# A change to a kernel

A Trainium2 kernel in raw Bass. Each change is traced through the code before it is run; then its result is given, and at the end why.

## The inputs

From the reference program:

~~~python
kernel_name = 'mk_xattn_ffn_d1_seqx_r4_7d5f06'
~~~

The reference program's inputs, by name, type and shape:

~~~text
x: float32 [32, 256, 256]
ctx_1024: float32 [32, 256, 256]
mask_BxS2_bf0: bool [32, 256]
L0_xattn_Wq: float32 [256, 1024]
L0_xattn_Wk: float32 [256, 1024]
L0_xattn_Wv: float32 [256, 1024]
L0_xattn_Wo: float32 [1024, 256]
L0_xattn_bo: float32 [256]
L0_ffn_router_w: float32 [32, 256]
L0_ffn_router_b: float32 [32]
L0_ffn_weights1: float32 [32, 256, 64]
L0_ffn_bias1: float32 [32, 64]
L0_ffn_weights2: float32 [32, 64, 256]
L0_ffn_bias2: float32 [32, 256]
~~~

## The kernel

This version passes the check below. Parts that the changes do not touch are left out, as marked.

~~~python
import numpy as np
import concourse.bass as bass
import concourse.mybir as mybir
F32 = mybir.dt.float32
F32R = mybir.dt.float32r
BF16 = mybir.dt.bfloat16
I32 = mybir.dt.int32
U32 = mybir.dt.uint32
U8 = mybir.dt.uint8
ALU = mybir.AluOpType
ACT = mybir.ActivationFunctionType
AX = mybir.AxisListType
B, N, D, H, DH = 32, 256, 256, 16, 64
INNER = H * DH
E, FH = 32, 64
PAIRS = H // 2
STEPS = B * PAIRS
TOK = B * N
PAGES = (TOK - (E - 1) + 127) // 128 + (E - 1)
ROW = 260
C_MEAN, C_RSTD, C_ID, C_EXP = 256, 257, 258, 259
GRP = 5
NRT, NFW, NFX, NFO = 4, 12, 4, 8
NFH = 3
NGRP = PAGES // GRP
WCOL = 128 + 256 + 1
FLT_MAX = float(np.finfo(np.float32).max)
EPS = 1e-5
ITEMS = [("xT", 0), ("v", 2), ("cT", 0), ("v", 3), ("x2T", 0), ("lg", 0), ("v", 0), ("v", 1)]
AHEAD = 3
SLOTS = 4
NXR = 3
FIRST, LAST = -13, STEPS + 20
def items_of(i):
    row, k = i // PAIRS, i % PAIRS
    out = []
    if 0 <= i + AHEAD < STEPS:
        out.append(("qk", (i + AHEAD) // PAIRS, (i + AHEAD) % PAIRS))
    kind, idx = ITEMS[k]
    out.append((kind, row - 2 if kind in ("x2T", "lg") else row if kind == "v" and idx >= 2 else row + 1, idx))
    return [it for it in out if 0 <= it[1] < B]
def attention_ffn_kernel(nc, x, ctx, mask, wq, wk, wv, wo, bo, rwt, rb, fw, out):
    from contextlib import ExitStack
# ... lines 44 to 46 left out
    order = [it for i in range(FIRST, LAST) for it in items_of(i)]
    seq = {it: n for n, it in enumerate(order)}
    with ExitStack() as c:
        def sb(name, shape, dt=F32):
            return c.enter_context(nc.sbuf_tensor(name, shape, dt))
        def sem(name):
            return c.enter_context(nc.semaphore(name))
        pages = nc.dram_tensor("pages", [PAGES * 128, ROW], F32, kind="Internal").ap()
        pages_g = pages.rearrange("(g p) c -> p g c", p=128)
        W = {n: (sb(n + "h", [128, 2, INNER], F32R), sb(n + "l", [128, 2, INNER], F32R)) for n in ("q", "k", "v")}
        WO = (sb("woh", [128, PAIRS, D], F32R), sb("wol", [128, PAIRS, D], F32R))
        RWT = sb("rwt", [128, 2, E])
        RB = sb("rb", [128, 2, E])
        BO = sb("bo", [128, 2, D])
        ident = sb("ident", [128, 128])
        tri = sb("tri", [128, 128], BF16)
        ones = sb("ones", [128, 128], BF16)
        iota = sb("iota", [128, E])
        iota_i = sb("iotai", [128, E], I32)
        mhalf = sb("mhalf", [128, 2])
        onesf = sb("onesf", [128, E])
        pre = sb("pre", [128, ROW])
        X = sb("x", [128, 2, 2, D])
        CT = sb("ct", [128, 2, 2, D])
        XBO = sb("xbo", [128, 2, 2, D])
        XH = sb("xh", [128, 2, D])
        XT = (sb("xth", [128, 2, 2, N], F32R), sb("xtl", [128, 2, 2, N], F32R))
        CTT = (sb("ctth", [128, 2, 2, N], F32R), sb("cttl", [128, 2, 2, N], F32R))
        QK = sb("qk", [128, SLOTS, 4, N], F32R)
        QK2 = sb("qk2", [128, SLOTS, 2, 2, N], F32R)
        V = sb("v", [128, 2, 2, INNER])
        PBT = sb("pbt", [128, 2, 2, 2, 386])
        PB, PT = PBT[:, 0, :, :, :], PBT[:, 1, :, :, :]
        OT = (sb("oth", [128, 2, N], F32R), sb("otl", [128, 2, N], F32R))
        MK = sb("mk", [128, 2, N], U8)
        MF = sb("mf", [128, N])
        MN = sb("mn", [128, N])
        M = sb("m", [128, 2, 384])
        DG = sb("dg", [128, 2, 128])
        dgr = sb("dgr", [128, 1])
        dg4 = sb("dg4", [128, 2, 2])
        st1, mv1, ve1, rs1 = sb("st1", [128, 2, 6]), sb("mv1", [128, 2, 2]), sb("ve1", [128, 2]), sb("rs1", [128, 2])
        st2, ve2 = sb("st2", [128, 2, 6]), sb("ve2", [128, 2])
        nm, sm, rc = (sb(n, [128, 2, 4]) for n in ("nm", "sm", "rc"))
        sd = sb("sd", [128, 2, 2])
        XR = sb("xr", [128, NXR, 2, ROW])
        XX = sb("xx", [128, 2, 2, D])
        XH2, X2T = XX[:, 0, :, :], XX[:, 1, :, :]
        LG = sb("lg", [128, 2, E])
# ... lines 96 to 98 left out
        OH = sb("oh", [128, 2, E], BF16)
        RK = sb("rk", [128, 2, E])
# ... lines 101 to 114 left out
        xx_flat = XX[:, :, :, :].rearrange("p a t d -> p (a t d)")
        def parts(a, n, count, at=0):
            return [a[:, at + j * n:at + (j + 1) * n] for j in range(count)]
        RT = [a.rearrange("p (g c) -> p g c", g=GRP) for a in parts(v_flat, GRP * ROW, 3) + parts(pbt_flat, GRP * ROW, 1)]
        FW = parts(pbt_flat, WCOL, 4, GRP * ROW) + parts(ct_flat, WCOL, 2) + parts(xbo_flat, WCOL, 2) + parts(xr_flat, WCOL, 4)
        FX = parts(xx_flat, D, 4)
        FXT, FHT = parts(x_flat, D, 2), parts(x_flat, 128, NFH, 2 * D)
        FO = [MF[:, :], MN[:, :], DG[:, :, :].rearrange("p j n -> p (j n)")] + parts(M[:, :, :].rearrange("p j n -> p (j n)"), D, 3) + parts(XH[:, :, :].rearrange("p t d -> p (t d)"), D, 2)
        PIECES = [("q", 0), ("k", 0), ("v", 0), ("q", 1), ("k", 1), ("v", 1), ("o", 0)]
        STG = [v_flat[:, 0:1024], v_flat[:, 1024:2048], pbt_flat[:, 0:1024], pbt_flat[:, 1024:2048], pbt_flat[:, 2048:3072],
               xx_flat[:, :], v_flat[:, 2048:4096]]
        def piece(k, part):
            n, half = PIECES[k]
            if n == "o":
                return STG[k].rearrange("p (c n) -> p c n", c=PAIRS), WO[part][:, :, :]
            return STG[k].rearrange("p (c n) -> p c n", c=2), W[n][part][:, :, half * 512:half * 512 + 512]
        PS = c.enter_context(nc.psum_tensor("ps", [128, 8, 512], F32))
        B_S, B_PT, B_O, B_WO, B_IT = 0, 2, 4, 5, 6
        RKP = PS[:, B_O, 320:320 + 3 * E]
        l_w = [sem(f"l_w{k}") for k in range(len(PIECES))]
        l_qk = [sem(f"l_qk{j}") for j in range(SLOTS)]
        l_c = [sem(f"l_c{j}") for j in range(5)]
        l_x, l_ct, l_mk = ([sem(f"{n}{j}") for j in range(2)] for n in ("l_x", "l_ct", "l_mk"))
        l_pre = [sem(f"l_pre{j}") for j in range(NGRP)]
        p_s, p_it, p_pt, p_pv, p_wo, p_rk = (sem(n) for n in ("p_s", "p_it", "p_pt", "p_pv", "p_wo", "p_rk"))
        a_w, a_ex, a_pt, a_oh, a_xt, a_ct, a_qk, a_v, a_x2t = (
            sem(n) for n in ("a_w", "a_ex", "a_pt", "a_oh", "a_xt", "a_ct", "a_qk", "a_v", "a_x2t"))
        (v_c, v_w, v_mx, v_rc, v_pn, v_ol, v_xt, v_ct, v_st, v_xh, v_dg, v_x2, v_s2, v_xh2, v_lg, v_oh, v_cn, v_sc, v_ad, v_t, v_ql, v_fx, v_m8, v_mi, v_ex) = (
            sem(n) for n in ("v_c", "v_w", "v_mx", "v_rc", "v_pn", "v_ol", "v_xt", "v_ct", "v_st", "v_xh", "v_dg", "v_x2", "v_s2", "v_xh2",
                             "v_lg", "v_oh", "v_cn", "v_sc", "v_ad", "v_t", "v_ql", "v_fx", "v_m8", "v_mi", "v_ex"))
        g_c, g_rs, g_xb, g_m, g_r2, g_id, g_nd, g_a, g_t = (
            sem(n) for n in ("g_c", "g_rs", "g_xb", "g_m", "g_r2", "g_id", "g_nd", "g_a", "g_t"))
        g_sc = [[sem(f"g_sc{j}{t}") for t in range(2)] for j in range(NXR)]
        f_rt = [sem(f"f_rt{j}") for j in range(NRT)]
        f_w = [sem(f"f_w{j}") for j in range(NFW)]
        f_o = [sem(f"f_o{j}") for j in range(NFO)]
        fv_x, fp_t, fa_t, fp_h, fa_h, fp_y, fv_o, fv_1 = (
            sem(n) for n in ("fv_x", "fp_t", "fa_t", "fp_h", "fa_h", "fp_y", "fv_o", "fv_1"))
        def waiter(eng):
            seen = {}
            def need(s, n):
                if n > seen.get(s.name, 0):
                    seen[s.name] = n
                    eng.wait_ge(s, n)
            return need
        def evacuated(n):
            if n < 0:
                return []
            kind, b, idx = order[n]
            return {"xT": [(a_xt, b + 1), (v_xt, b + 1)], "cT": [(a_ct, b + 1), (v_ct, b + 1)],
                    "qk": [(a_qk, PAIRS * b + idx + 1), (v_ql, PAIRS * b + idx + 1)], "v": [(a_v, 4 * b + idx + 1)],
                    "x2T": [(a_x2t, b + 1)], "lg": [(v_lg, b + 1)]}[kind]
        def bank_of(it):
            return B_IT + seq[it] % 2
        def jobs(i, k):
            b, r = divmod(i - k, PAIRS)
            return b if r == 0 and 0 <= b < B else None
        SPLITS = {-5: (0, 1), -3: (2,), -2: (3, 4), -1: (5, 6)}
        K_ST1, K_RS1, K_XH = -12, -10, -9
        K_LOAD, K_M, K_DG, K_XB = -17, -6, -4, -3
        K_X2, K_RS2, K_XH2, K_LG, K_RK, K_PG, K_SCAN, K_ADDR = 11, 13, 19, 21, 24, 25, 26, 27
        block = c.enter_context(nc.Block())
        @block.sync
        def _(sp):
            need = waiter(sp)
            def load(b):
                j = b % 2
                if b >= 2:
                    need(v_xh, 2 * (b - 1))
                    need(g_xb, b - 1)
                sp.dma_start(X[:, j, :, :], x_v[b]).then_inc(l_x[j], 16)
                if b >= 2:
                    need(p_it, seq[("cT", b - 2, 0)] + 1)
                sp.dma_start(CT[:, j, :, :], c_v[b]).then_inc(l_ct[j], 16)
                if b >= 2:
                    need(g_m, 4 * (b - 1))
                sp.dma_start(MK[:, j, :], mask[b].partition_broadcast(128)).then_inc(l_mk[j], 16)
            def spread(i):
                j = i % SLOTS
                need(v_ql, i + 1)
                need(p_s, 2 * (i - SLOTS + 1))
                for h in range(2):
                    own, other = slice(64 * h, 64 * h + 64), slice(64 - 64 * h, 128 - 64 * h)
                    sp.dma_start(QK2[own, j, h, :, :].bitcast(F32), QK[own, j, 0:2, :].bitcast(F32)).then_inc(l_qk[j], 16)
                    sp.dma_start(QK2[other, j, h, :, :].bitcast(F32), QK[own, j, 0:4:3, :].bitcast(F32)).then_inc(l_qk[j], 16)
            def weights(k):
                n, half = PIECES[k]
                src = {"q": wq, "k": wk, "v": wv, "o": wo}[n].rearrange("(c p) n -> p c n", p=128)
                sp.dma_start(piece(k, 0)[0], src if n == "o" else src[:, :, half * 512:half * 512 + 512]).then_inc(l_w[k], 16)
            load(0)
            for k in range(len(PIECES)):
                weights(k)
            load(1)
            sp.dma_start(BO[:, 0, :], bo.partition_broadcast(128)).then_inc(l_c[0], 16)
            sp.dma_start(BO[:, 1, :], bo.partition_broadcast(128)).then_inc(l_c[1], 16)
            sp.dma_start(RWT[:, :, :], rwt.rearrange("(c p) e -> p c e", p=128)).then_inc(l_c[2], 16)
            sp.dma_start(RB[:, 0, :], rb.partition_broadcast(128)).then_inc(l_c[3], 16)
            sp.dma_start(RB[:, 1, :], rb.partition_broadcast(128)).then_inc(l_c[4], 16)
            need(g_c, 2)
            for i in range(FIRST, LAST):
                if 0 <= i + AHEAD < STEPS:
                    spread(i + AHEAD)
                b = jobs(i, K_LOAD)
                if b is not None and b >= 2:
                    load(b)
                if 0 <= i < NGRP:
                    sp.dma_start(pages_g[:, GRP * i:GRP * i + GRP, :],
                                 pre[:, :].unsqueeze(1).to_broadcast([128, GRP, ROW])).then_inc(l_pre[i], 16)
            for j in range(NXR):
# ... lines 224 to 226 left out
            def rows(g):
                if g >= NRT:
                    j0 = GRP * (g - NRT + 1)
                    need(fv_o, j0)
                    for j in range(max(j0 - NFO, 0), j0):
                        need(f_o[j % NFO], 16 * (j // NFO + 1))
                sp.dma_start(RT[g % NRT], pages_g[:, GRP * g:GRP * g + GRP, :]).then_inc(f_rt[g % NRT], 16)
            rows(0)
            rows(1)
            for j in range(PAGES):
# ... lines 237 to 239 left out
                need(f_rt[g % NRT], 16 * (g // NRT + 1))
                e = sp.value_load(RT[g % NRT][0:1, j % GRP, C_EXP:C_EXP + 1].bitcast(I32), min_val=0, max_val=E - 1)
                need(fp_y, j - NFW + 1)
                need(fa_h, j - NFW + 1)
                sp.dma_start(FW[j % NFW], fw[bass.ds(e, 1), :, :]).then_inc(f_w[j % NFW], 16)
            for j in range(NFO):
                need(f_o[j], 16 * len(range(j, PAGES, NFO)))
        @block.tensor
        def _(pe):
            need = waiter(pe)
            need(g_c, 12)
            def product(dst, stat, mov, first, last):
                (sh, sl), (mh, ml) = stat, mov
                pe.matmul(dst, sh, mh, start=first, stop=False)
                pe.matmul(dst, sh, ml, start=False, stop=False)
                return pe.matmul(dst, sl, mh, start=False, stop=last)
            def item(it):
# ... lines 257 to 262 left out
                if kind in ("xT", "cT"):
# ... lines 264 to 269 left out
                    for ch in range(2):
                        for t in range(2):
                            ins = pe.transpose(bank[:, ch * 256 + t * 128:ch * 256 + t * 128 + 128],
                                               src[:, t, ch * 128:ch * 128 + 128], ident[:, :])
                elif kind == "qk":
                    need(v_w, 2 if idx < 4 else 5)
                    need(v_xt, b + 1)
                    need(v_ct, b + 1)
                    for s, (w, a) in enumerate((("q", XT), ("k", CTT))):
                        for ch in range(2):
                            ins = product(bank[:, s * N:s * N + N],
                                          [t[:, ch, idx * 128:idx * 128 + 128] for t in W[w]],
                                          [t[:, j, ch, :] for t in a], ch == 0, ch == 1)
                elif kind == "v":
# ... lines 284 to 286 left out
                    for ch in range(2):
                        ins = product(bank, [a[:, j, ch, t * 128:t * 128 + 128] for a in CTT],
                                      [w[:, ch, half * 512:half * 512 + 512] for w in W["v"]], ch == 0, ch == 1)
                elif kind == "x2T":
                    need(v_xh2, 2 * (b + 1))
                    for ch in range(2):
                        for t in range(2):
                            ins = pe.transpose(bank[:, ch * 256 + t * 128:ch * 256 + t * 128 + 128],
                                               XH2[:, t, ch * 128:ch * 128 + 128], ident[:, :])
                elif kind == "lg":
                    need(l_c[2], 16)
                    need(a_x2t, b + 1)
                    for t in range(2):
                        for ch in range(2):
                            ins = pe.matmul(bank[:, t * E:t * E + E], X2T[:, ch, t * 128:t * 128 + 128], RWT[:, ch, :],
                                            start=ch == 0, stop=ch == 1)
                ins.then_inc(p_it, 1)
            def scores(i):
                j = i % SLOTS
                need(l_qk[j], 64 * (i // SLOTS + 1))
                need(v_mx, 4 * i)
                for qb in range(2):
                    q, n = slice(qb * 128, qb * 128 + 128), 128 + 128 * qb
                    for h in range(2):
                        pe.matmul(PS[:, B_S + h, qb * 128:qb * 128 + n], QK2[:, j, h, 0, q], QK2[:, j, h, 1, 0:n], start=True, stop=False)
                    for h in range(2):
                        r = slice(64 * h, 64 * h + 64)
                        ins = pe.matmul(PS[:, B_S + h, qb * 128:qb * 128 + n], QK[r, j, 2, q], QK[r, j, 1, 0:n], start=False, stop=True)
                        if qb == 1:
                            ins.then_inc(p_s, 1)
            def transposes(i):
                for h in range(2):
                    need(v_pn, 4 * i + 3 + h)
                    need(a_pt, 2 * (i - 1) + h + 1)
                    for k in range(3):
                        ins = pe.transpose(PS[:, B_PT + h, k * 128 + k // 2:k * 128 + k // 2 + 128],
                                           PB[:, i % 2, h, k * 128:k * 128 + 128], ident[:, :])
                    ins.then_inc(p_pt, 1)
            def ranks_of(b):
                i = min(PAIRS * b + K_RK - 2, STEPS)
                need(v_oh, 2 * (b + 1))
                need(a_oh, i)
                need(v_ol, i)
                pe.matmul(RKP[:, 0:E], tri[:, :], OH[:, 0, :], start=True, stop=True)
                pe.matmul(RKP[:, E:2 * E], tri[:, :], OH[:, 1, :], start=True, stop=False)
                pe.matmul(RKP[:, E:2 * E], ones[:, :], OH[:, 0, :], start=False, stop=True)
                pe.matmul(RKP[:, 2 * E:3 * E], ones[:, :], OH[:, 0, :], start=True, stop=False)
                pe.matmul(RKP[:, 2 * E:3 * E], ones[:, :], OH[:, 1, :], start=False, stop=True).then_inc(p_rk, 1)
            def values(i):
                b, p = divmod(i, PAIRS)
# ... lines 337 to 343 left out
                for k in range(2):
                    for h in range(2):
                        col = (2 * p + h) * 64
                        ins = pe.matmul(PS[64 * h:64 * h + 64, B_O, 128 * k:N + 1], V[:, j, k, col:col + 64],
                                        PT[:, i % 2, h, 257 * k:257 + 129 * k], start=k == 0, stop=k == 1)
                ins.then_inc(p_pv, 1)
            def project(i):
                b, p = divmod(i, PAIRS)
# ... lines 352 to 356 left out
                for t in range(2):
                    (oh, ol), (wh, wl) = [a[:, i % 2, t * 128:t * 128 + 128] for a in OT], [w[:, p, :] for w in WO]
                    dst = PS[:, B_WO, t * D:t * D + D]
                    pe.matmul(dst, oh, wh, start=p == 0 and t == 0, stop=False, skip_group_check=True)
                    pe.matmul(dst, oh, wl, start=False, stop=False, skip_group_check=True)
                    ins = pe.matmul(dst, ol, wh, start=False, stop=p == PAIRS - 1, skip_group_check=True)
                ins.then_inc(p_wo, 1)
            for i in range(FIRST, LAST):
                its = items_of(i)
# ... lines 366 to 380 left out
            def f_transposes(j):
                need(fv_x, j + 1)
                if j < 2:
                    need(v_mx, 4 * STEPS)
                need(fa_t, j - 1)
                for ch in range(2):
                    ins = pe.transpose(PS[:, j % 2, ch * 128:ch * 128 + 128], FX[j % NFX][:, ch * 128:ch * 128 + 128], ident[:, :])
                ins.then_inc(fp_t, 1)
            def f_hidden(j):
                need(fa_t, j + 1)
                need(f_w[j % NFW], 16 * (j // NFW + 1))
                need(fa_h, j - NFH + 1)
                for ch in range(2):
                    ins = pe.matmul(PS[0:FH, (2, 3, 6)[j % NFH], 0:128], FW[j % NFW][:, ch * FH:ch * FH + FH], FXT[j % 2][:, ch * 128:ch * 128 + 128],
                                    start=ch == 0, stop=ch == 1)
                ins.then_inc(fp_h, 1)
            def f_out(j):
                need(fa_h, j + 1)
                need(fv_o, j - 2)
                pe.matmul(PS[:, (4, 5, 7)[j % 3], 0:D], FHT[j % NFH][0:FH + 1, :], FW[j % NFW][0:FH + 1, 128:128 + D],
                          start=True, stop=True).then_inc(fp_y, 1)
            need(a_pt, 2 * STEPS)
            need(a_oh, STEPS)
# ... lines 404 to 414 left out
        def _(act):
            need = waiter(act)
            def split(k):
                need(l_w[k], 16)
                src, hi = piece(k, 0)
                act.copy(hi, src).then_inc(a_w, 1)
            def evacuate(it):
                kind, b, idx = it
                if kind == "lg":
                    return
                j = b % 2
                bank = PS[:, bank_of(it), :]
                need(p_it, seq[it] + 1)
                if kind == "xT":
                    act.copy(XT[0][:, j, :, :].rearrange("p c n -> p (c n)"), bank).then_inc(a_xt, 1)
                elif kind == "cT":
                    act.copy(CTT[0][:, j, :, :].rearrange("p c n -> p (c n)"), bank).then_inc(a_ct, 1)
                elif kind == "qk":
                    i = PAIRS * b + idx
                    need(p_s, 2 * (i - SLOTS + 1))
                    act.copy(QK[:, i % SLOTS, 0:2, :].rearrange("p s n -> p (s n)"), bank).then_inc(a_qk, 1)
                elif kind == "v":
                    need(v_w, 2 if b == 0 else 7)
                    t, half = idx % 2, idx // 2
                    act.copy(V[:, j, t, half * 512:half * 512 + 512], bank).then_inc(a_v, 1)
                else:
                    act.copy(X2T[:, :, :].rearrange("p c n -> p (c n)"), bank).then_inc(a_x2t, 1)
            for i in range(FIRST, LAST):
                its = items_of(i)
                for k in SPLITS.get(i, ()):
                    split(k)
                if 0 <= i - 3 < STEPS:
                    k = i - 3
                    need(v_fx, k + 1)
                    need(p_wo, k - 1)
                    act.copy(OT[0][:, k % 2, :], PS[:, B_O, 0:N]).then_inc(a_oh, 1)
                if 0 <= i < STEPS:
                    for h in range(2):
                        for qb in range(2):
                            q = 2 * h + qb
                            need(v_mx, 4 * i + q + 1)
                            need(v_rc, 3 * (i - 1))
                            buf = PB[:, i % 2, h, qb * 128:128 + 256 * qb]
                            act.activation(buf, buf, ACT.Exp, bias=nm[:, i % 2, q:q + 1], scale=-1.0,
                                           accum_out=sm[:, i % 2, q:q + 1]).then_inc(a_ex, 1)
                if 0 <= i - 1 < STEPS:
                    k = i - 1
                    for h in range(2):
                        need(p_pt, 2 * k + h + 1)
                        need(p_pv, k - 1)
                        need(v_w, 5)
                        act.copy(PT[:, k % 2, h, 0:385], PS[:, B_PT + h, 0:385]).then_inc(a_pt, 1)
                for it in its:
                    evacuate(it)
            def f_relu(j):
                need(fp_h, j + 1)
                need(fp_y, j - NFH + 1)
                act.activation(FHT[j % NFH][0:FH, :], PS[0:FH, (2, 3, 6)[j % NFH], 0:128], ACT.Relu,
                               bias=FW[j % NFW][0:FH, WCOL - 1:WCOL], scale=1.0).then_inc(fa_h, 1)
            def f_xt(j):
                need(fp_t, j + 1)
                need(fp_h, j - 1)
                act.copy(FXT[j % 2], PS[:, j % 2, 0:D]).then_inc(fa_t, 1)
            need(p_it, len(order))
            need(fv_1, NFH)
# ... lines 480 to 485 left out
        def _(dve):
            need = waiter(dve)
            at = [0]
            def chain(ins):
                at[0] += 1
                ins.then_inc(v_t, 1)
                need(v_t, at[0])
            dve.memset(ones[:, :], 1.0).then_inc(v_c, 1)
            dve.memset(cnt[:, :, :], 0.0).then_inc(v_c, 1)
            dve.memset(incl[:, :], 0.0).then_inc(v_c, 1)
            dve.memset(PS[:, B_PT:B_PT + 2, 256:257], 0.0).then_inc(v_c, 1)
            def split(k):
                need(a_w, k + 1)
                src, hi = piece(k, 0)
                dve.tensor_tensor(piece(k, 1)[1], src, hi.bitcast(F32), ALU.subtract).then_inc(v_w, 1)
            def qk_low(it):
                i = PAIRS * it[1] + it[2]
                need(a_qk, i + 1)
                dve.tensor_tensor(QK[:, i % SLOTS, 2:4, :].rearrange("p s n -> p (s n)"), PS[:, bank_of(it), :],
                                  QK[:, i % SLOTS, 0:2, :].rearrange("p s n -> p (s n)").bitcast(F32), ALU.subtract).then_inc(v_ql, 1)
            def low(it):
                kind, b, _i = it
                hi, lo, a, v = [t[:, b % 2, :, :] for t in (XT if kind == "xT" else CTT)] + ([a_xt, v_xt] if kind == "xT" else [a_ct, v_ct])
                need(a, b + 1)
                dve.tensor_tensor(lo.rearrange("p c n -> p (c n)"), PS[:, bank_of(it), :],
                                  hi.rearrange("p c n -> p (c n)").bitcast(F32), ALU.subtract).then_inc(v, 1)
            def stats1(b, t):
                need(l_x[b % 2], 16 * (b // 2 + 1))
                need(g_rs, 2 * b)
                need(v_st, 4 * b)
                need(v_xh, 2 * b)
                dve.bn_stats(st1[:, t, :], X[:, b % 2, t, :]).then_inc(v_st, 1)
            def moments1(b):
                for t in range(2):
                    need(v_st, 4 * b + t + 1)
                    dve.bn_aggr(mv1[:, t, :], st1[:, t, :]).then_inc(v_st, 1)
            def norm1(b):
                need(g_rs, 2 * (b + 1))
                need(v_st, 4 * (b + 1))
                if b >= 1:
                    need(p_it, seq[("xT", b - 1, 0)] + 1)
                for t in range(2):
                    dve.tensor_scalar(XH[:, t, :], X[:, b % 2, t, :], mv1[:, t, 0:1], rs1[:, t:t + 1],
                                      ALU.subtract, ALU.mult).then_inc(v_xh, 1)
            def degenerate(b):
                j = b % 2
                need(g_m, 4 * (b + 1))
                need(v_dg, 3 * b)
                need(v_fx, PAIRS * (b - 1))
                need(v_rc, 3 * PAIRS * (b - 1))
                dve.tensor_tensor_scan(DG[:, j, :], MF[:, 0:128], MF[:, 0:128], 1.0, ALU.mult, ALU.min).then_inc(v_dg, 1)
                dve.tensor_reduce(dgr[:, :], M[:, j, 0:128], AX.X, ALU.max).then_inc(v_dg, 1)
                need(v_dg, 3 * b + 2)
                dve.tensor_scalar(dg4[:, j, :], dgr[:, 0:1].to_broadcast([128, 2]),
                                  -FLT_MAX, float(N - 128), ALU.is_equal, ALU.mult).then_inc(v_dg, 1)
            def masked(i):
                b = i // PAIRS
                need(g_m, 4 * (b + 1))
                need(v_w, 5)
                for h in range(2):
                    need(p_s, 2 * i + h + 1)
                    need(p_pt, 2 * (i - 2) + h + 1)
                    need(a_ex, 4 * (i - 1))
                    for qb in range(2):
                        s = slice(qb * 128, 128 + 256 * qb)
                        q = 2 * h + qb
                        dve.tensor_tensor_reduce(out=PB[:, i % 2, h, s], in0=PS[:, B_S + h, s], in1=M[:, b % 2, s], scale=-0.125,
                                                 scalar=FLT_MAX, op0=ALU.add, op1=ALU.min,
                                                 accum_out=nm[:, i % 2, q:q + 1]).then_inc(v_mx, 1)
            def normalise(i):
                b, j = i // PAIRS, i % 2
                need(a_ex, 4 * i + 4)
                need(v_dg, 3 * (b + 1))
                need(v_pn, 4 * (i - 1))
                sums, recs = (t[:, j, :].rearrange("p (h q) -> p h q", q=2) for t in (sm, rc))
                dve.tensor_tensor(sd[:, j, :], sums[:, :, 0], dg4[:, b % 2, :], ALU.add).then_inc(v_rc, 1)
                dve.reciprocal(recs[:, :, 1], sums[:, :, 1]).then_inc(v_rc, 1)
                need(v_rc, 3 * i + 1)
                dve.reciprocal(recs[:, :, 0], sd[:, j, :]).then_inc(v_rc, 1)
                for n, q in enumerate((1, 3, 0, 2)):
                    need(v_rc, 3 * i + (2 if n < 2 else 3))
                    h, qb = q // 2, q % 2
                    buf = PB[:, j, h, qb * 128:128 + 256 * qb]
                    dve.tensor_scalar(buf, buf, rc[:, j, q:q + 1], None, ALU.mult).then_inc(v_pn, 1)
            def mean_rows(k):
                need(p_pv, k + 1)
                need(v_dg, 3 * (k // PAIRS + 1))
                dve.scalar_tensor_tensor(PS[:, B_O, 0:128], DG[:, k // PAIRS % 2, :], PS[:, B_O, N:N + 1], PS[:, B_O, 0:128],
                                         ALU.mult, ALU.add).then_inc(v_fx, 1)
            def o_low(k):
                need(a_oh, k + 1)
                dve.tensor_tensor(OT[1][:, k % 2, :], PS[:, B_O, 0:N], OT[0][:, k % 2, :].bitcast(F32), ALU.subtract).then_inc(v_ol, 1)
            def residual(b):
                j = b % NXR
                need(p_wo, PAIRS * (b + 1))
                need(g_xb, b + 1)
                for t in range(2):
                    need(g_sc[j][t], 16 * (b // NXR))
                dve.tensor_tensor(XR[:, j, :, 0:D], PS[:, B_WO, :].rearrange("p (t d) -> p t d", t=2), XBO[:, b % 2, :, :],
                                  ALU.add).then_inc(v_x2, 1)
            def stats2(b, t):
                need(v_x2, b + 1)
                need(v_s2, 4 * b)
                dve.bn_stats(st2[:, t, :], XR[:, b % NXR, t, 0:D]).then_inc(v_s2, 1)
            def moments2(b):
                for t in range(2):
                    need(v_s2, 4 * b + t + 1)
                    dve.bn_aggr(XR[:, b % NXR, t, C_MEAN:C_RSTD + 1], st2[:, t, :]).then_inc(v_s2, 1)
            def norm2(b):
                j = b % NXR
                need(g_r2, 2 * (b + 1))
                need(v_s2, 4 * (b + 1))
                if b >= 1:
                    need(p_it, seq[("x2T", b - 1, 0)] + 1)
                for t in range(2):
                    dve.tensor_scalar(XH2[:, t, :], XR[:, j, t, 0:D], XR[:, j, t, C_MEAN:C_MEAN + 1], XR[:, j, t, C_RSTD:C_RSTD + 1],
                                      ALU.subtract, ALU.mult).then_inc(v_xh2, 1)
            def logits(b):
                it = ("lg", b, 0)
                need(p_it, seq[it] + 1)
                need(l_c[3], 16)
                need(l_c[4], 16)
                need(v_mi, 2 * b)
                dve.tensor_tensor(LG[:, :, :], PS[:, bank_of(it), 0:2 * E].rearrange("p (t e) -> p t e", t=2), RB[:, :, :],
                                  ALU.add).then_inc(v_lg, 1)
            def greatest(b):
                need(v_lg, b + 1)
                for t in range(2):
                    dve.max(mx8[:, t, :], LG[:, t, :]).then_inc(v_m8, 1)
            def expert(b):
                need(v_m8, 2 * (b + 1))
                need(v_ex, 2 * b)
                for t in range(2):
                    dve.max_index(ix8[:, t, :], mx8[:, t, :], LG[:, t, :]).then_inc(v_mi, 1)
            def expert_out(b):
                need(v_mi, 2 * (b + 1))
                need(v_oh, 2 * b)
                dve.tensor_copy(ixf[:, :], ix8[:, :, 0]).then_inc(v_ex, 1)
                dve.tensor_copy(XR[:, b % NXR, :, C_EXP].bitcast(I32), ix8[:, :, 0]).then_inc(v_ex, 1)
            def one_hot(b):
                need(v_ex, 2 * (b + 1))
                need(v_ad, b)
                need(p_rk, b)
                for t in range(2):
                    dve.tensor_scalar(OH[:, t, :], iota[:, :], ixf[:, t:t + 1], None, ALU.is_equal).then_inc(v_oh, 1)
            def ranks(b):
                need(p_rk, b + 1)
                need(p_pv, min(PAIRS * b + K_RK - 1, STEPS))
                need(g_a, b)
                need(v_cn, 2 * b)
                old, new = cnt[:, b % 2, :], cnt[:, (b + 1) % 2, :]
                dve.tensor_tensor(RK[:, :, :], RKP[:, 0:2 * E].rearrange("p (t e) -> p t e", t=2),
                                  old.unsqueeze(1).to_broadcast([128, 2, E]), ALU.add).then_inc(v_cn, 1)
                dve.tensor_tensor(new, RKP[:, 2 * E:3 * E], old, ALU.add).then_inc(v_cn, 1)
                need(v_cn, 2 * b + 2)
            def scan(b):
                need(g_nd, b + 1)
                need(g_a, b)
                need(v_sc, 2 * b)
                dve.tensor_copy(pages_n[:, :], incl[:, E - 1:E]).then_inc(v_sc, 1)
                need(v_sc, 2 * b + 1)
                dve.tensor_tensor_scan(incl[:, :], onesf[:, :], need_t[:, :], pages_n[:, 0:1], ALU.mult, ALU.add).then_inc(v_sc, 1)
            def addresses(b):
                need(g_a, b + 1)
# ... lines 650 to 652 left out
                for t in range(2):
                    ins = dve.tensor_tensor_reduce(out=pg_s[:, t, :], in0=OH[:, t, :], in1=pg_a[:, t, :], scale=1.0, scalar=0.0,
                                                   op0=ALU.mult, op1=ALU.add, accum_out=adr[:, t:t + 1])
                    at[0] += 1
                    ins.then_inc(v_t, 1)
                need(v_t, at[0])
                dve.tensor_copy(adri[:, :], adr[:, :]).then_inc(v_ad, 1)
# ... lines 660 to 662 left out
            FIRSTLY = ((K_PG, ranks),)
            EARLY = ((K_ST1 + 2, moments1), (K_XH, norm1), (K_DG, degenerate),
                     (K_X2, residual), (K_X2 + 2, moments2), (K_XH2, norm2), (K_LG + 1, greatest), (K_LG + 2, expert_out),
                     (K_SCAN, scan), (K_ADDR, addresses))
            LATE = ((K_ST1, lambda b: stats1(b, 0)), (K_ST1 + 1, lambda b: stats1(b, 1)),
                    (K_X2, lambda b: stats2(b, 0)), (K_X2 + 1, lambda b: stats2(b, 1)),
                    (K_LG, logits), (K_LG + 1, expert), (K_LG + 2, one_hot))
            def run_jobs(i, todo):
                for k, job in todo:
                    b = jobs(i, k)
                    if b is not None:
                        job(b)
# ... lines 675 to 697 left out
            def f_norm(j):
                g = j // GRP
                need(f_rt[g % NRT], 16 * (g // NRT + 1))
                need(fp_t, j - NFX + 1)
                r = RT[g % NRT][:, j % GRP, :]
                dve.tensor_scalar(FX[j % NFX], r[:, 0:D], r[:, C_MEAN:C_MEAN + 1], r[:, C_RSTD:C_RSTD + 1],
                                  ALU.subtract, ALU.mult).then_inc(fv_x, 1)
            def f_final(j):
                need(fp_y, j + 1)
                need(f_o[j % NFO], 16 * (j // NFO))
                dve.scalar_tensor_tensor(FO[j % NFO], PS[:, (4, 5, 7)[j % 3], 0:D], 0.0, RT[j // GRP % NRT][:, j % GRP, 0:D],
                                         ALU.max, ALU.add).then_inc(fv_o, 1)
            need(p_pv, STEPS)
            for k in range(NFH):
# ... lines 712 to 718 left out
        def _(gp):
            need = waiter(gp)
            at = [0]
            def chain(ins):
                at[0] += 1
                ins.then_inc(g_t, 1)
                need(g_t, at[0])
            done = [0]
            def const(ins):
                done[0] += 1
                ins.then_inc(g_c, 1)
                need(g_c, done[0])
            const(gp.memset(pre[:, :], 0.0))
            const(gp.memset(pre[:, C_ID:C_ID + 1].bitcast(I32), TOK))
            const(gp.memset(ident[:, :], 1.0))
            const(gp.affine_select(ident[:, :], ident[:, :], [[-1, 128]], ALU.is_equal, 0.0, base=0, channel_multiplier=1))
            const(gp.memset(tri[:, :], 1.0))
            const(gp.affine_select(tri[:, :], tri[:, :], [[1, 128]], ALU.is_gt, 0.0, base=0, channel_multiplier=-1))
            const(gp.iota(iota_i[:, :], [[1, E]], base=0, channel_multiplier=0))
            const(gp.tensor_copy(iota[:, :], iota_i[:, :]))
            const(gp.memset(mhalf[:, :], -0.5))
            const(gp.memset(lim[:, :], 0.0))
            const(gp.memset(off[:, :], 0.0))
            const(gp.memset(onesf[:, :], 1.0))
            def rstd1(b):
                need(v_st, 4 * (b + 1))
                need(v_xh, 2 * b)
                chain(gp.tensor_scalar(ve1[:, :], mv1[:, :, 1], EPS, None, ALU.add))
                gp.tensor_tensor(rs1[:, :], ve1[:, :], mhalf[:, :], ALU.pow).then_inc(g_rs, 2)
                need(g_rs, 2 * (b + 1))
            def x_bias(b):
                need(l_c[0], 16)
                need(l_c[1], 16)
                need(l_x[b % 2], 16 * (b // 2 + 1))
                need(v_x2, b - 1)
                gp.tensor_tensor(XBO[:, b % 2, :, :], X[:, b % 2, :, :], BO[:, :, :], ALU.add).then_inc(g_xb, 1)
            def mask_tile(b):
                j = b % 2
                need(l_mk[j], 16 * (b // 2 + 1))
                need(v_dg, 3 * b)
                need(v_mx, 4 * PAIRS * (b - 1))
                gp.tensor_copy(MF[:, :], MK[:, j, :]).then_inc(g_m, 1)
                need(g_m, 4 * b + 1)
                gp.tensor_scalar(MN[:, :], MF[:, :], -FLT_MAX, None, ALU.mult).then_inc(g_m, 1)
                need(g_m, 4 * b + 2)
                gp.affine_select(M[:, j, 0:128], MN[:, 0:128], [[-1, 128]], ALU.is_ge, -FLT_MAX, base=0,
                                 channel_multiplier=1).then_inc(g_m, 1)
                gp.affine_select(M[:, j, 128:384], MN[:, :], [[-1, 256]], ALU.is_ge, -FLT_MAX, base=128,
                                 channel_multiplier=1).then_inc(g_m, 1)
                need(g_m, 4 * b + 4)
            def rstd2(b):
                j = b % NXR
                need(v_s2, 4 * (b + 1))
                gp.tensor_scalar(ve2[:, :], XR[:, j, :, C_RSTD], EPS, None, ALU.add).then_inc(g_r2, 1)
                need(g_r2, 2 * b + 1)
                gp.tensor_tensor(XR[:, j, :, C_RSTD], ve2[:, :], mhalf[:, :], ALU.pow).then_inc(g_r2, 1)
                gp.iota(XR[:, j, :, C_ID].bitcast(I32), [[128, 2]], base=N * b, channel_multiplier=1).then_inc(g_id, 1)
            def new_pages(b):
                need(v_cn, 2 * b + 2)
                need(v_sc, 2 * b)
                chain(gp.tensor_tensor(pg_d[:, :], cnt[:, (b + 1) % 2, :], lim[:, :], ALU.subtract))
                chain(gp.tensor_scalar(pg_n1[:, :], pg_d[:, :], 0.0, None, ALU.is_gt))
                chain(gp.tensor_scalar(pg_n2[:, :], pg_d[:, :], 128.0, None, ALU.is_gt))
                gp.tensor_tensor(need_t[:, :], pg_n1[:, :], pg_n2[:, :], ALU.add).then_inc(g_nd, 1)
                need(g_nd, b + 1)
            def two(a):
                return a[:, :].unsqueeze(1).to_broadcast([128, 2, E])
            def place(b):
                need(v_sc, 2 * (b + 1))
# ... lines 788 to 795 left out
                need(v_ad, b)
                gp.tensor_tensor(pg_a[:, :, :], pg_a0[:, :, :], pg_gd[:, :, :], ALU.add).then_inc(g_a, 1)
                need(g_a, b + 1)
                chain(gp.tensor_tensor(pg_nD[:, :], pg_n1[:, :], pg_D[:, :], ALU.mult))
# ... lines 800 to 802 left out
            def dispatch(b):
                need(v_ad, b + 1)
                need(g_id, b + 1)
                for g in range(NGRP):
                    need(l_pre[g], 16)
                for t in range(2):
                    gp.indirect_dma_start(pages[:, :], bass.IndirectOffsetOnAxis(adri[:, t:t + 1], 0), XR[:, b % NXR, t, :], None,
                                          bounds_check=PAGES * 128 - 1, oob_is_err=False).then_inc(g_sc[b % NXR][t], 16)
            for i in range(FIRST, LAST):
                for k, job in ((K_RS1, rstd1), (K_M, mask_tile), (K_XB, x_bias), (K_RS2, rstd2), (K_PG, new_pages),
# ... lines 813 to 816 left out
            for j in range(PAGES):
                need(fv_o, j + 1)
                gp.indirect_dma_start(out_v, bass.IndirectOffsetOnAxis(RT[j // GRP % NRT][:, j % GRP, C_ID:C_ID + 1].bitcast(I32), 0), FO[j % NFO], None,
                                      bounds_check=TOK - 1, oob_is_err=False).then_inc(f_o[j % NFO], 16)
_OUTS = [((B, N, D), "float32")]
def kernel(x, ctx_1024, mask_BxS2_bf0, L0_xattn_Wq, L0_xattn_Wk, L0_xattn_Wv, L0_xattn_Wo, L0_xattn_bo, L0_ffn_router_w,
# ... lines 823 to 837 left out
    for name, a in given.items():
        a = _np.ascontiguousarray(a)
        arrays[f"in_{name}_dram"] = a
        args.append(nc.dram_tensor(f"in_{name}_dram", a.shape, _mybir.dt.from_np(a.dtype), kind="ExternalInput").ap())
    for i, (shape, dtype) in enumerate(_OUTS):
        args.append(nc.dram_tensor(f"out_{i}_dram", shape, _mybir.dt.from_np(_np.dtype(dtype)), kind="ExternalOutput").ap())
# ... lines 844 to 847 left out
~~~

## The check

Each version is built for the chip and then run in the instruction-level simulator with its race detector on. The run must end, and the outputs must be finite and agree with the reference within bounds. A version can fail by a data race, a semaphore race, a deadlock, NaN or inf, wrong values, a read of memory that it has not written, or a refusal by the build. The simulator fills memory that was never written with NaN and refuses most reads of bytes that still belong to an earlier tile.

## Change 1, to the kernel above

~~~diff
--- before.py
+++ after.py
@@ -74,6 +74,7 @@
         CTT = (sb("ctth", [128, 2, 2, N], F32R), sb("cttl", [128, 2, 2, N], F32R))
         QK = sb("qk", [128, SLOTS, 4, N], F32R)
         QK2 = sb("qk2", [128, SLOTS, 2, 2, N], F32R)
+        KD = sb("kd", [128, SLOTS, 2, N], F32R)
         V = sb("v", [128, 2, 2, INNER])
         PBT = sb("pbt", [128, 2, 2, 2, 386])
         PB, PT = PBT[:, 0, :, :, :], PBT[:, 1, :, :, :]
@@ -130,6 +131,7 @@
             return STG[k].rearrange("p (c n) -> p c n", c=2), W[n][part][:, :, half * 512:half * 512 + 512]
         PS = c.enter_context(nc.psum_tensor("ps", [128, 8, 512], F32))
         B_S, B_PT, B_O, B_WO, B_IT = 0, 2, 4, 5, 6
+        SCORES = ((B_S + 1, 0, 1, 1), (B_S, 0, 0, 0), (B_S, 128, 1, 0), (B_S, N, 0, 1))
         RKP = PS[:, B_O, 320:320 + 3 * E]
         l_w = [sem(f"l_w{k}") for k in range(len(PIECES))]
         l_qk = [sem(f"l_qk{j}") for j in range(SLOTS)]
@@ -142,8 +144,8 @@
         (v_c, v_w, v_mx, v_rc, v_pn, v_ol, v_xt, v_ct, v_st, v_xh, v_dg, v_x2, v_s2, v_xh2, v_lg, v_oh, v_cn, v_sc, v_ad, v_t, v_ql, v_fx, v_m8, v_mi, v_ex) = (
             sem(n) for n in ("v_c", "v_w", "v_mx", "v_rc", "v_pn", "v_ol", "v_xt", "v_ct", "v_st", "v_xh", "v_dg", "v_x2", "v_s2", "v_xh2",
                              "v_lg", "v_oh", "v_cn", "v_sc", "v_ad", "v_t", "v_ql", "v_fx", "v_m8", "v_mi", "v_ex"))
-        g_c, g_rs, g_xb, g_m, g_r2, g_id, g_nd, g_a, g_t = (
-            sem(n) for n in ("g_c", "g_rs", "g_xb", "g_m", "g_r2", "g_id", "g_nd", "g_a", "g_t"))
+        g_c, g_rs, g_xb, g_m, g_r2, g_id, g_nd, g_a, g_t, g_kd = (
+            sem(n) for n in ("g_c", "g_rs", "g_xb", "g_m", "g_r2", "g_id", "g_nd", "g_a", "g_t", "g_kd"))
         g_sc = [[sem(f"g_sc{j}{t}") for t in range(2)] for j in range(NXR)]
         f_rt = [sem(f"f_rt{j}") for j in range(NRT)]
         f_w = [sem(f"f_w{j}") for j in range(NFW)]
@@ -191,12 +193,14 @@
                 sp.dma_start(MK[:, j, :], mask[b].partition_broadcast(128)).then_inc(l_mk[j], 16)
             def spread(i):
                 j = i % SLOTS
+                need(g_kd, 1)
                 need(v_ql, i + 1)
                 need(p_s, 2 * (i - SLOTS + 1))
                 for h in range(2):
                     own, other = slice(64 * h, 64 * h + 64), slice(64 - 64 * h, 128 - 64 * h)
                     sp.dma_start(QK2[own, j, h, :, :].bitcast(F32), QK[own, j, 0:2, :].bitcast(F32)).then_inc(l_qk[j], 16)
                     sp.dma_start(QK2[other, j, h, :, :].bitcast(F32), QK[own, j, 0:4:3, :].bitcast(F32)).then_inc(l_qk[j], 16)
+                    sp.dma_start(KD[own, j, :, 128 * h:128 * h + 128].bitcast(F32), QK[own, j, 1:4:2, 0:128].bitcast(F32)).then_inc(l_qk[j], 16)
             def weights(k):
                 n, half = PIECES[k]
                 src = {"q": wq, "k": wk, "v": wv, "o": wo}[n].rearrange("(c p) n -> p c n", p=128)
@@ -303,17 +307,16 @@
                 ins.then_inc(p_it, 1)
             def scores(i):
                 j = i % SLOTS
-                need(l_qk[j], 64 * (i // SLOTS + 1))
+                need(l_qk[j], 96 * (i // SLOTS + 1))
                 need(v_mx, 4 * i)
-                for qb in range(2):
-                    q, n = slice(qb * 128, qb * 128 + 128), 128 + 128 * qb
-                    for h in range(2):
-                        pe.matmul(PS[:, B_S + h, qb * 128:qb * 128 + n], QK2[:, j, h, 0, q], QK2[:, j, h, 1, 0:n], start=True, stop=False)
-                    for h in range(2):
-                        r = slice(64 * h, 64 * h + 64)
-                        ins = pe.matmul(PS[:, B_S + h, qb * 128:qb * 128 + n], QK[r, j, 2, q], QK[r, j, 1, 0:n], start=False, stop=True)
-                        if qb == 1:
-                            ins.then_inc(p_s, 1)
+                def second(h, dst):
+                    r = slice(64 * h, 64 * h + 64)
+                    pe.matmul(dst, QK2[:, j, h, 0, 128:N], QK2[:, j, h, 1, :], start=True, stop=False)
+                    return pe.matmul(dst, QK[r, j, 2, 128:N], QK[r, j, 1, :], start=False, stop=True)
+                second(1, PS[:, B_S + 1, 0:N]).then_inc(p_s, 1)
+                for n, (q, k) in enumerate(((0, 0), (0, 1), (2, 0))):
+                    pe.matmul(PS[:, B_S, 0:N], QK[:, j, q, 0:128], KD[:, j, k, :], start=n == 0, stop=n == 2)
+                second(0, PS[:, B_S, N:2 * N]).then_inc(p_s, 1)
             def transposes(i):
                 for h in range(2):
                     need(v_pn, 4 * i + 3 + h)
@@ -449,14 +452,13 @@
                     need(p_wo, k - 1)
                     act.copy(OT[0][:, k % 2, :], PS[:, B_O, 0:N]).then_inc(a_oh, 1)
                 if 0 <= i < STEPS:
-                    for h in range(2):
-                        for qb in range(2):
-                            q = 2 * h + qb
-                            need(v_mx, 4 * i + q + 1)
-                            need(v_rc, 3 * (i - 1))
-                            buf = PB[:, i % 2, h, qb * 128:128 + 256 * qb]
-                            act.activation(buf, buf, ACT.Exp, bias=nm[:, i % 2, q:q + 1], scale=-1.0,
-                                           accum_out=sm[:, i % 2, q:q + 1]).then_inc(a_ex, 1)
+                    for n, (_bank, _at, h, qb) in enumerate(SCORES):
+                        q = 2 * h + qb
+                        need(v_mx, 4 * i + n + 1)
+                        need(v_rc, 3 * (i - 1))
+                        buf = PB[:, i % 2, h, qb * 128:128 + 256 * qb]
+                        act.activation(buf, buf, ACT.Exp, bias=nm[:, i % 2, q:q + 1], scale=-1.0,
+                                       accum_out=sm[:, i % 2, q:q + 1]).then_inc(a_ex, 1)
                 if 0 <= i - 1 < STEPS:
                     k = i - 1
                     for h in range(2):
@@ -542,16 +544,13 @@
                 b = i // PAIRS
                 need(g_m, 4 * (b + 1))
                 need(v_w, 5)
-                for h in range(2):
-                    need(p_s, 2 * i + h + 1)
-                    need(p_pt, 2 * (i - 2) + h + 1)
-                    need(a_ex, 4 * (i - 1))
-                    for qb in range(2):
-                        s = slice(qb * 128, 128 + 256 * qb)
-                        q = 2 * h + qb
-                        dve.tensor_tensor_reduce(out=PB[:, i % 2, h, s], in0=PS[:, B_S + h, s], in1=M[:, b % 2, s], scale=-0.125,
-                                                 scalar=FLT_MAX, op0=ALU.add, op1=ALU.min,
-                                                 accum_out=nm[:, i % 2, q:q + 1]).then_inc(v_mx, 1)
+                need(p_pt, 2 * (i - 1))
+                need(a_ex, 4 * (i - 1))
+                for n, (bank, at, h, qb) in enumerate(SCORES):
+                    need(p_s, 2 * i + (n > 0) + 1)
+                    q, s, width = 2 * h + qb, slice(qb * 128, 128 + 256 * qb), 128 + 128 * qb
+                    dve.tensor_tensor_reduce(out=PB[:, i % 2, h, s], in0=PS[:, bank, at:at + width], in1=M[:, b % 2, s], scale=-0.125,
+                                             scalar=FLT_MAX, op0=ALU.add, op1=ALU.min, accum_out=nm[:, i % 2, q:q + 1]).then_inc(v_mx, 1)
             def normalise(i):
                 b, j = i // PAIRS, i % 2
                 need(a_ex, 4 * i + 4)
@@ -740,6 +739,7 @@
             const(gp.memset(lim[:, :], 0.0))
             const(gp.memset(off[:, :], 0.0))
             const(gp.memset(onesf[:, :], 1.0))
+            gp.memset(KD[:, :, :, :].bitcast(F32), 0.0).then_inc(g_kd, 1)
             def rstd1(b):
                 need(v_st, 4 * (b + 1))
                 need(v_xh, 2 * b)
~~~

### Trace

1. Hunks in order.
 - Allocation of `KD` [128, 4, 2, 256] F32R.
 - `SCORES`, a table of (bank, column, head, query block).
 - Semaphore `g_kd`.
 - `spread`: waits on `g_kd`, and gets one more DMA per head, QK to KD, on `l_qk[j]`.
 - `scores`: 96 in place of 64, and matmuls regrouped over banks 0 and 1.
 - ACT exp loop: runs in `SCORES` order.
 - `masked`: `SCORES` order, new PSUM columns, waits moved to the front.
 - GpSimd: memset of KD.

2. Space. KD takes 4·2·256·4 = 8192 bytes per partition. The printed large tensors are W 49152, WO 16384, QK and QK2 32768, V 16384, XT and CTT 16384, PBT 12352, X, CT and XBO 12288, XR 6240, and about 22 KB for the rest, some 184 KB in decimal. With the unprinted small tiles and KD this is near 196000. The Trainium skill's SBUF page gives about 208 KiB usable, 212992 bytes. That leaves well over 5 KiB for small [128, E] tiles. Semaphores total about 130 of the 256 on the core, of which some are reserved.

3. Who writes KD before the PE reads it? `gp.memset(KD[:, :, :, :].bitcast(F32), 0.0).then_inc(g_kd, 1)` writes every byte. Then `spread` writes, for head h, partitions 64h..64h+63, columns 128h..128h+127, planes 0 and 1, from `QK[own, j, 1:4:2, 0:128]`, that is planes 1 and 3, k high and k low. Both sides are 64×2×128 with a contiguous last dim, and partitions come from dim 0. The off-diagonal blocks keep their zeros for the whole run, since no other printed line writes KD and no alias list names it.

4. Is the memset ordered before the DMAs and the matmuls? `need(g_kd, 1)` stands in SP's stream before the first KD DMA, and the PE waits for `l_qk`, raised only by the DMAs of `spread`, which all stand behind that wait. Memset, DMA, matmul is a closed chain. The memset follows the twelve `const` calls, which wait only on their own `g_c`, so it cannot stall. The PE's `need(g_c, 12)` still counts twelve.

5. DMA counts. Each spread issues 2·3 = 6 DMAs of 16, so 96. For i = 0, slot 0, the wait is 96; for i = 4 it is 192; for i = 255, slot 3, 255//4+1 = 64 and the wait is 6144. Could increments of the next use fill an earlier wait? Spread(i+4) needs `p_s` ≥ 2(i+1), which comes after scores(i) waited for its full 96. Only one use per slot is in flight, and the full count means that all six have landed.

6. WAR on the slot. `need(p_s, 2 * (i - SLOTS + 1))` for i = 4 is 2: both increments of scores(0). The second increment sits on the last matmul, after the three KD matmuls; the TensorE page says matmuls complete in program order. KD and QK are therefore free. The KD DMA's reads of QK end before `l_qk` reaches 96, hence before `p_s`, so ACT's copy and `qk_low` of the next use come later. RAW on QK: `v_ql` ≥ i+1 follows `qk_low`, which followed `a_qk`.

7. Arithmetic of the packed group. `QK[:, j, q, 0:128]` holds both heads over 128 partitions, and KD is block diagonal. Columns 0:128 of bank B_S thus get head 0's product and 128:256 head 1's. Pairs (0,0), (0,1), (2,0) are qh·kh, qh·kl, ql·kh. The old form gave the same three, since QK2 stacks kh on `own` and kl on `other` against qh, followed by ql·kh. Query block 0 sees 128 keys, as before. `second(h)` uses queries 128:256 and all 256 keys, the old qb = 1 case. Only the summation order changes for block 0.

8. PSUM bits. In bank 0 the group on columns 0:256 runs start, middle, stop. Then `second(0, PS[:, B_S, N:2 * N])` starts with `first_mm`, which clears bits over the bank but not data. Does that break the first group? It is already finished, so its data stays; the columns are disjoint. Bank 1 holds only 0:256. Each output is 256 fp32 inside one 512-column bank.

9. Row tiles. The PSUM page warns about different row tiles writing one bank at once. The sequence is full, rows 64–127 (bank 1), full ×3 (bank 0), full (bank 0), rows 0–63 (bank 0). Neighbours always overlap in array rows, so no two disjoint row tiles are adjacent; the two half-row matmuls are separated by four full ones and use different banks.

10. Engine collision. For n = 0 DVE waits for 2i+1, raised by the last matmul into bank 1, and reads bank 1 while the PE writes bank 0. For n = 1..3 it waits for 2i+2, after the last write to bank 0. The next scores(i+1) waits `v_mx` ≥ 4(i+1), all four reads. No bank is shared in time between the two engines.

11. `masked` shapes. The n = 0 entry (1, 0, 1, 1) reads 256 columns, with M and PB at 128:384. Entry (0, 0, 0, 0) reads 0:128; (0, 128, 1, 0) reads 128:256; (0, 256, 0, 1) reads 256:512. Output slices have the same widths, and q = 3, 0, 2, 1 covers each `nm` column once. The loop name `at` is local to `masked`, so the outer counter list used by `chain` is untouched. One PSUM tensor input per instruction is legal.

12. Removed waits. The old `p_pt` count was 2(i−2)+h+1, at most 2(i−1); the new front wait is 2(i−1), the stronger for both heads. It covers PB reuse of step i−2. `a_ex` 4(i−1) is kept, covering `nm`. Could the earlier wait deadlock? It concerns step i−2's transposes, which the h = 1 part demanded anyway before masked(i) could end; scores(i) does not wait on masked(i).

13. ACT. Exp n waits `v_mx` 4i+n+1, the same order DVE increments in. For i = 0 the first exp takes q = 3 after count 1, the last q = 1 after 4. `normalise` waits for all four, so its 1, 3, 0, 2 order is unaffected, and `v_rc` still protects `sm`.

14. The PE and DVE schedule loops are partly left out; `masked(i)` and `scores(i)` keep their signatures and their four and two increments per step, so other printed counts (`mask_tile`, `f_transposes`) stay valid.

15. Forecast: no fault follows from the printed lines. The riskiest new access is the PE's read of KD's off-diagonal zeros, closed by `need(g_kd, 1)` followed by `need(l_qk[j], 96 * (i // SLOTS + 1))`. Residual doubt lies with rounding order near router ties and the builder. The version should pass.

Verdict before the run: it passes the check (chance of passing: 90 in 100).

### Result

The version passed the check.

## Why change 1 passed

A near version failed with a data race:

~~~text
PsumBankConflict: PSUM bank conflict (core 0): PE WRITE(ps) and the earlier PE WRITE(ps) both use PSUM bank 1, partitions 0-31, and nothing orders them: the earlier instruction is PE instruction #61 and engine PE is only synchronized with PE instructions through #38. PSUM collision: two Tensor Engine matmuls from different row tiles (stationary operands at SBUF partitions 0 and 64, tiling mode 64x128) write the same PSUM bank quadrant (partitions 0-127 and 0-127) without ordering. The PE array runs different row tiles of one tiling mode concurrently; on trn2 this is NRT error 1004 (PSUM_COLLISION) at 4 or more fp32 columns per matmul and silently wrong sums at 1-2 columns.
[cut]
~~~

From that version to this one (the hunks that bear on the fault; one other is left out):

~~~diff
--- before.py
+++ after.py
@@ -132,4 +132,5 @@
         PS = c.enter_context(nc.psum_tensor("ps", [128, 8, 512], F32))
         B_S, B_PT, B_O, B_WO, B_IT = 0, 2, 4, 5, 6
+        SCORES = ((B_S + 1, 0, 1, 1), (B_S, 0, 0, 0), (B_S, 128, 1, 0), (B_S, N, 0, 1))
         RKP = PS[:, B_O, 320:320 + 3 * E]
         l_w = [sem(f"l_w{k}") for k in range(len(PIECES))]
@@ -309,12 +310,12 @@
                 need(l_qk[j], 96 * (i // SLOTS + 1))
                 need(v_mx, 4 * i)
+                def second(h, dst):
+                    r = slice(64 * h, 64 * h + 64)
+                    pe.matmul(dst, QK2[:, j, h, 0, 128:N], QK2[:, j, h, 1, :], start=True, stop=False)
+                    return pe.matmul(dst, QK[r, j, 2, 128:N], QK[r, j, 1, :], start=False, stop=True)
+                second(1, PS[:, B_S + 1, 0:N]).then_inc(p_s, 1)
                 for n, (q, k) in enumerate(((0, 0), (0, 1), (2, 0))):
-                    ins = pe.matmul(PS[:, B_S, 0:N], QK[:, j, q, 0:128], KD[:, j, k, :], start=n == 0, stop=n == 2)
-                ins.then_inc(p_s, 1)
-                for h in range(2):
-                    pe.matmul(PS[:, B_S + 1, h * N:h * N + N], QK2[:, j, h, 0, 128:N], QK2[:, j, h, 1, :], start=True, stop=False)
-                    r = slice(64 * h, 64 * h + 64)
-                    ins = pe.matmul(PS[:, B_S + 1, h * N:h * N + N], QK[r, j, 2, 128:N], QK[r, j, 1, :], start=False, stop=True)
-                ins.then_inc(p_s, 1)
+                    pe.matmul(PS[:, B_S, 0:N], QK[:, j, q, 0:128], KD[:, j, k, :], start=n == 0, stop=n == 2)
+                second(0, PS[:, B_S, N:2 * N]).then_inc(p_s, 1)
             def transposes(i):
                 for h in range(2):
@@ -547,12 +547,9 @@
                 need(p_pt, 2 * (i - 1))
                 need(a_ex, 4 * (i - 1))
-                for qb in range(2):
-                    need(p_s, 2 * i + qb + 1)
-                    s, n = slice(qb * 128, 128 + 256 * qb), 128 + 128 * qb
-                    for h in range(2):
-                        q = 2 * h + qb
-                        dve.tensor_tensor_reduce(out=PB[:, i % 2, h, s], in0=PS[:, B_S + qb, h * n:h * n + n], in1=M[:, b % 2, s],
-                                                 scale=-0.125, scalar=FLT_MAX, op0=ALU.add, op1=ALU.min,
-                                                 accum_out=nm[:, i % 2, q:q + 1]).then_inc(v_mx, 1)
+                for n, (bank, at, h, qb) in enumerate(SCORES):
+                    need(p_s, 2 * i + (n > 0) + 1)
+                    q, s, width = 2 * h + qb, slice(qb * 128, 128 + 256 * qb), 128 + 128 * qb
+                    dve.tensor_tensor_reduce(out=PB[:, i % 2, h, s], in0=PS[:, bank, at:at + width], in1=M[:, b % 2, s], scale=-0.125,
+                                             scalar=FLT_MAX, op0=ALU.add, op1=ALU.min, accum_out=nm[:, i % 2, q:q + 1]).then_inc(v_mx, 1)
             def normalise(i):
                 b, j = i // PAIRS, i % 2
~~~

The change could most easily have broken where the two 64-row matmuls, `QK[r, j, 2, 128:N]` against `QK[r, j, 1, :]`, write PSUM. For head 0 the stationary operand starts at partition 0, for head 1 at 64, so they are different row tiles. The rule, from the message and from the PSUM page of the Trainium skill, is that different row tiles of one tiling mode must not write one bank quadrant without ordering.

The near version put both heads' second blocks in bank 1: `PS[:, B_S + 1, h * N:h * N + N]`, with only one full-row matmul between the two half-row ones. Its run reported bank 1, partitions 0 and 64, mode 64x128, two PE writes that nothing orders. Likely these are the two half-row matmuls, since they alone have 64 rows there; the message gives #61 for one and no id for the other.

The passing version sends head 1 to `PS[:, B_S + 1, 0:N]` and head 0 to `PS[:, B_S, N:2 * N]`. Within a step the half-row writes never share a bank. In the next step each head returns to its own bank and row tile. Bank 0's other matmuls use all 128 rows. DVE and ACT follow the new order through `SCORES`.

On a chip. No chip run of this version is shown, and a pass in the simulator leaves that open.

The trace in hindsight. Step 9 decided it: it raised row tiles and noted that the two half-row matmuls "use different banks", which is what separates this version from the near one. Its other ground is false as a protection: "Neighbours always overlap in array rows, so no two disjoint row tiles are adjacent". The near version also had a full-row matmul between its half-row writes and still failed; the separate banks are what count. Step 2 put the printed tensors at "some 184 KB" with unprinted tiles estimated, so its space verdict was partly a guess; the build settles it. Step 14 rested on schedule loops left out. The result also settles the doubt over rounding near router ties, for the check's inputs.

To carry over. When matmuls with stationary operands on different 64-row halves are regrouped over PSUM banks, check that no two of them write the same bank quadrant unordered; a full-row matmul issued between them did not count as ordering here.
